# One Perceiver layer: cross-attention, GAT-style self-attention and top-2 expert feed-forward

A Trainium2 kernel in Tile, and a series of changes to it. Each change is traced through the code, then its result is given.

At the checked sizes D = 512, T = 64, NT = 512 (four row tiles), E = 8 and the expert hidden width is 2048, so one weight panel is 8 KB per partition and an expert has twelve panels. The kernel runs cross-attention in `cross` and self-attention with routing in `selfa`. In `selfa` each token row is scattered to two places in the DRAM table `sorted_x`. In `ffn`, `block` multiplies 128 rows of one expert by panels that rotate through `early` (3 slots) and `late` (13 slots), stores to `sorted_y`, and repeats under `tc.If` while the expert holds more rows; the last loop gathers two rows per token. Tile derives every semaphore from the recorded accesses to tiles, DRAM tables included, and a slot passes on only after all accessors of its former tile.

## The inputs

The reference program's inputs, by name, type and shape:

~~~text
x: float32 [8, 64, 512]
ctx_1024: float32 [8, 1601, 512]
L0_xattn_Wq: float32 [512, 512]
L0_xattn_bq: float32 [512]
L0_xattn_Wk: float32 [512, 512]
L0_xattn_bk: float32 [512]
L0_xattn_Wv: float32 [512, 512]
L0_xattn_bv: float32 [512]
L0_xattn_Wo: float32 [512, 512]
L0_xattn_bo: float32 [512]
L0_attn_Wl: float32 [512, 512]
L0_attn_Wr: float32 [512, 512]
L0_attn_att_l: float32 [1, 64]
L0_attn_att_r: float32 [1, 64]
L0_attn_Wf: float32 [512, 512]
L0_attn_ln_gamma: float32 [512]
L0_attn_ln_beta: float32 [512]
L0_ffn_router_w: float32 [8, 512]
L0_ffn_router_b: float32 [8]
L0_ffn_w1: float32 [8, 4096, 512]
L0_ffn_b1: float32 [8, 4096]
L0_ffn_w2: float32 [8, 512, 2048]
L0_ffn_b2: float32 [8, 512]
~~~

## The kernel

This version passes the check below.

~~~python
import math
from contextlib import ExitStack
import concourse.bass as bass
import concourse.tile as tile
from concourse import mybir
from concourse.masks import make_identity
from concourse._compat import with_exitstack
F32 = mybir.dt.float32
AF = mybir.ActivationFunctionType
ALU = mybir.AluOpType
AX = mybir.AxisListType
PSUM = bass.MemoryType.PSUM
P = 128
EPS = 1e-5
@with_exitstack
def tile_perceiver_layer(
    ctx: ExitStack,
    tc: tile.TileContext,
    x: bass.AP,
    context: bass.AP,
    wqT: bass.AP,
    bq: bass.AP,
    wk: bass.AP,
    bk: bass.AP,
    wvT: bass.AP,
    bv: bass.AP,
    woT: bass.AP,
    bo: bass.AP,
    wlT: bass.AP,
    wrT: bass.AP,
    att_l: bass.AP,
    att_r: bass.AP,
    wfT: bass.AP,
    ln_gamma: bass.AP,
    ln_beta: bass.AP,
    router_wT: bass.AP,
    router_b: bass.AP,
    w1: bass.AP,
    b1: bass.AP,
    w2: bass.AP,
    b2: bass.AP,
    out: bass.AP,
):
    nc = tc.nc
    B, T, D = x.shape
    S = context.shape[1]
    NT = B * T
    NTT = NT // P
    ND = D // P
    H = 8
    HD = D // H
    E = b2.shape[0]
    NP1 = w1.shape[1]
    NP2 = w2.shape[1]
    SB = 512
    NSB = -(-S // SB)
    SCALE = 1.0 / math.sqrt(D / 16)
    xf = x.flatten_outer_dims()
    outf = out.flatten_outer_dims()
    const = ctx.enter_context(tc.tile_pool(name="const", bufs=1))
    small = ctx.enter_context(tc.tile_pool(name="small", bufs=4))
    work = ctx.enter_context(tc.tile_pool(name="work", bufs=2))
    ident = const.tile([P, P], F32, name="ident")
    make_identity(nc, ident)
    eps = const.tile([P, 1], F32, name="eps")
    nc.vector.memset(eps, EPS)
    xs = const.tile([P, NTT, D], F32, name="xs")
    nc.sync.dma_start(out=xs, in_=xf.rearrange("(t p) d -> p t d", p=P))
    def load_cols(src, name):
        t = const.tile([P, src.shape[1]], F32, name=name)
        nc.scalar.dma_start(out=t, in_=src)
        return t
    def load_rows(src, name, pool=const):
        t = pool.tile([P, src.shape[0]], F32, name=name)
        nc.scalar.dma_start(out=t, in_=src.partition_broadcast(P))
        return t
    bq_sb = load_cols(bq, "bq_sb")
    bk_sb = load_cols(bk, "bk_sb")
    bv_sb = load_cols(bv, "bv_sb")
    b1_sb = load_cols(b1, "b1_sb")
    attl_sb = load_rows(att_l, "attl_sb")
    attr_sb = load_rows(att_r, "attr_sb")
    rb_sb = load_rows(router_b, "rb_sb")
    b2_sb = const.tile([E, D], F32, name="b2_sb")
    nc.scalar.dma_start(out=b2_sb, in_=b2)
    rw_sb = const.tile([P, ND, E], F32, name="rw_sb")
    nc.scalar.dma_start(out=rw_sb, in_=router_wT)
    same = const.tile([P, P], F32, name="same")
    nc.gpsimd.memset(same, 0.0)
    for i in range(P // T):
        nc.gpsimd.memset(same[i * T : (i + 1) * T, i * T : (i + 1) * T], 1.0)
    stacked = const.tile([P, T], F32, name="stacked")
    nc.vector.tensor_tensor(stacked, ident[:, 0:T], ident[:, T : 2 * T], ALU.add)
    before = const.tile([P, E, E], F32, name="before")
    nc.gpsimd.memset(before, 0.0)
    for e in range(1, E):
        nc.gpsimd.memset(before[:, e, 0:e], 1.0)
    tri = const.tile([P, P], F32, name="tri")
    nc.gpsimd.memset(tri, 1.0)
    nc.gpsimd.affine_select(
        out=tri, in_=tri, pattern=[[1, P]], compare_op=ALU.is_gt, fill=0.0, base=0,
        channel_multiplier=-1,
    )
    ones = const.tile([P, P], F32, name="ones")
    nc.gpsimd.memset(ones, 1.0)
    first = const.tile([P, E], F32, name="first")
    for e in range(E):
        nc.gpsimd.memset(first[:, e : e + 1], float(e * NT))
    masks = const.tile([P, NTT, E], F32, name="masks")
    place = const.tile([P, NTT, 2], mybir.dt.int32, name="place")
    weight = const.tile([P, NTT, 2], F32, name="weight")
    counts = const.tile([1, E], mybir.dt.int32, name="counts")
    dram = ctx.enter_context(tc.tile_pool(name="dram", bufs=1, space=bass.MemoryType.DRAM))
    sorted_x = dram.tile([E * NT, D], F32, name="sorted_x")
    sorted_y = dram.tile([E * NT, D], F32, name="sorted_y")
    NPAN = NP1 + NP2
    PAN = w1.shape[4]
    EARLY, LATE = 3, 13
    early = ctx.enter_context(tc.tile_pool(name="early", bufs=EARLY))
    panels = {}
    def load_panel(n, pool):
        e, i = divmod(n, NPAN)
        t = pool.tile([P, PAN], F32, tag="panel", name="panel")
        src = w1[e, i, :, 0, :] if i < NP1 else w2[e, i - NP1].rearrange("p c d -> p (c d)")
        nc.sync.dma_start(out=t, in_=src)
        panels[n] = t
    def layernorm(dst, src):
        stats = small.tile([P, 6], F32, tag="stats", name="stats")
        mv = small.tile([P, 2], F32, tag="mv", name="mv")
        rstd = small.tile([P, 1], F32, tag="rstd", name="rstd")
        nc.vector.bn_stats(out=stats, in_=src)
        nc.vector.bn_aggr(out=mv, in_=stats)
        nc.scalar.activation(rstd, mv[:, 1:2], AF.Sqrt, bias=eps)
        nc.vector.reciprocal(rstd, rstd)
        nc.vector.tensor_scalar(dst, src, mv[:, 0:1], rstd, ALU.subtract, ALU.mult)
    with ExitStack() as attn:
        wide_const = attn.enter_context(tc.tile_pool(name="wide_const", bufs=1))
        hT = wide_const.tile([P, ND, NT], F32, name="hT")
        xr = wide_const.tile([P, NTT, D], F32, name="xr")
        bo_sb = load_rows(bo, "bo_sb", wide_const)
        gamma_sb = load_rows(ln_gamma, "gamma_sb", wide_const)
        beta_sb = load_rows(ln_beta, "beta_sb", wide_const)
        wpool = attn.enter_context(tc.tile_pool(name="wpool", bufs=3))
        ps = attn.enter_context(tc.tile_pool(name="ps", bufs=2, space=PSUM))
        def load_weight(src, eng):
            t = wpool.tile([P, ND, D], F32, tag="w", name="w")
            eng.dma_start(out=t, in_=src.rearrange("(k p) e -> p k e", p=P))
            return t
        def transpose_tile(dst, src, t):
            tr = ps.tile([P, ND, P], F32, tag="tr", name="tr")
            for k in range(ND):
                nc.tensor.transpose(tr[:, k, :], src[:, k * P : (k + 1) * P], ident)
            nc.vector.tensor_copy(dst[:, :, t * P : (t + 1) * P], tr)
        def project_T(dst, w, src, bias):
            for m in range(ND):
                mm = ps.tile([P, NT], F32, tag="mm", name="mm", bufs=3)
                for k in range(ND):
                    nc.tensor.matmul(
                        mm,
                        w[:, k, m * P : (m + 1) * P],
                        src[:, k, :],
                        start=(k == 0),
                        stop=(k == ND - 1),
                    )
                if bias is None:
                    nc.vector.tensor_copy(dst[:, m, :], mm)
                else:
                    nc.scalar.activation(
                        dst[:, m, :], mm, AF.Identity, bias=bias[:, m : m + 1]
                    )
        def project(w, src, t):
            mm = ps.tile([P, D], F32, tag="mm", name="mm", bufs=3)
            for k in range(ND):
                nc.tensor.matmul(
                    mm,
                    src[:, k, t * P : (t + 1) * P],
                    w[:, k, :],
                    start=(k == 0),
                    stop=(k == ND - 1),
                )
            return mm
        with ExitStack() as cross:
            cpool = cross.enter_context(tc.tile_pool(name="cpool", bufs=7))
            tpool = cross.enter_context(tc.tile_pool(name="tpool", bufs=2))
            one = cross.enter_context(tc.tile_pool(name="one", bufs=1))
            wq_sb = load_weight(wqT, nc.sync)
            wk_sb = load_weight(wk, nc.sync)
            wv_sb = load_weight(wvT, nc.gpsimd)
            wo_sb = load_weight(woT, nc.gpsimd)
            for t in range(NTT):
                xn = work.tile([P, D], F32, tag="xn", name="xn")
                layernorm(xn, xs[:, t, :])
                transpose_tile(hT, xn, t)
            qT = one.tile([P, ND, NT], F32, tag="qT", name="qT")
            project_T(qT, wq_sb, hT, bq_sb)
            qkT = one.tile([P, ND, NT], F32, tag="qkT", name="qkT")
            project_T(qkT, wk_sb, qT, None)
            qb = one.tile([P, NTT], F32, tag="qb", name="qb")
            qb_ps = ps.tile([P, NTT], F32, tag="sc", name="qb_ps")
            for t in range(NTT):
                for k in range(ND):
                    nc.tensor.matmul(
                        qb_ps[:, t : t + 1],
                        qT[:, k, t * P : (t + 1) * P],
                        bk_sb[:, k : k + 1],
                        start=(k == 0),
                        stop=(k == ND - 1),
                    )
            nc.vector.tensor_scalar(qb, qb_ps, SCALE, None, ALU.mult)
            for t in range(NTT):
                cs = {}
                for j in range(NSB):
                    n = min(SB, S - j * SB)
                    for i in range(2):
                        src = context[2 * t + i, j * SB : j * SB + n, :]
                        if n == SB:
                            c = cpool.tile([P, SB // P, D], F32, tag="c", name="c")
                            nc.sync.dma_start(
                                out=c, in_=src.rearrange("(c p) d -> p c d", p=P)
                            )
                        else:
                            assert n <= P
                            c = cpool.tile([P, 1, D], F32, tag="cl", name="cl", bufs=3)
                            nc.sync.dma_start(out=c[:n, 0, :], in_=src)
                        cs[j, i] = c
                sc = one.tile([P, S], F32, tag="sc", name="sc")
                mx = small.tile([P, NSB], F32, tag="mx", name="mx")
                for j in range(NSB):
                    n = min(SB, S - j * SB)
                    cT = []
                    for i in range(2):
                        ct = tpool.tile([P, ND, SB], F32, tag="cT", name="cT")
                        for k in range(ND):
                            tr = ps.tile([P, SB], F32, tag="tr", name="tr")
                            for c in range(-(-n // P)):
                                w = min(P, n - c * P)
                                nc.tensor.transpose(
                                    tr[:, c * P : c * P + w],
                                    cs[j, i][:w, c, k * P : (k + 1) * P],
                                    ident[:w, :w],
                                )
                            if k % 2:
                                nc.scalar.copy(ct[:, k, :n], tr[:, :n])
                            else:
                                nc.vector.tensor_copy(ct[:, k, :n], tr[:, :n])
                        cT.append(ct)
                    sc_ps = ps.tile([P, SB], F32, tag="sc", name="sc_ps")
                    for k in range(ND):
                        for i in range(2):
                            r = t * P + i * T
                            nc.tensor.matmul(
                                sc_ps[i * T : (i + 1) * T, :n],
                                qkT[:, k, r : r + T],
                                cT[i][:, k, :n],
                                start=(k == 0),
                                stop=(k == ND - 1),
                            )
                    blk = sc[:, j * SB : j * SB + n]
                    nc.scalar.activation(
                        blk, sc_ps[:, :n], AF.Identity, bias=qb[:, t : t + 1], scale=SCALE
                    )
                    nc.vector.tensor_reduce(mx[:, j : j + 1], blk, AX.X, ALU.max)
                nmax = small.tile([P, 1], F32, tag="nmax", name="nmax")
                nc.vector.tensor_reduce(nmax, mx, AX.X, ALU.max, negate=True)
                ssum = small.tile([P, 1], F32, tag="ssum", name="ssum")
                nc.scalar.activation(sc, sc, AF.Exp, bias=nmax, accum_out=ssum)
                rsum = small.tile([P, 1], F32, tag="rsum", name="rsum")
                nc.vector.reciprocal(rsum, ssum)
                av = ps.tile([P, D], F32, tag="mm", name="av", bufs=3)
                for j in range(NSB):
                    n = min(SB, S - j * SB)
                    nch = -(-n // P)
                    tr = ps.tile([P, SB // P, P], F32, tag="tr", name="tr")
                    for c in range(nch):
                        w = min(P, n - c * P)
                        s0 = j * SB + c * P
                        nc.tensor.transpose(tr[:w, c, :], sc[:, s0 : s0 + w], ident)
                    pT = tpool.tile([P, SB // P, P], F32, tag="pT", name="pT")
                    w = min(P, n)
                    nc.vector.tensor_copy(pT[:w, :nch, :], tr[:w, :nch, :])
                    for c in range(nch):
                        for i in range(2):
                            nc.tensor.matmul(
                                av[i * T : (i + 1) * T, :],
                                pT[:w, c, i * T : (i + 1) * T],
                                cs[j, i][:w, c, :],
                                start=(j == 0 and c == 0),
                                stop=(j == NSB - 1 and c == nch - 1),
                            )
                avg = work.tile([P, D], F32, tag="xn", name="avg")
                nc.vector.tensor_scalar(avg, av, rsum, None, ALU.mult)
                transpose_tile(hT, avg, t)
                if t < 2:
                    zeros = one.tile([P, D], F32, tag="zeros", name="zeros")
                    nc.gpsimd.tensor_scalar(zeros, avg, 0.0, 0.0, ALU.is_equal, ALU.mult)
                    for e in range(E):
                        nc.gpsimd.dma_start(
                            out=(sorted_x, sorted_y)[t][e * NT : (e + 1) * NT, :].rearrange(
                                "(j p) d -> p j d", p=P
                            ),
                            in_=zeros.unsqueeze(1).to_broadcast([P, NTT, D]),
                        )
                if t == 2:
                    for n in range(EARLY):
                        load_panel(n, early)
            vT = one.tile([P, ND, NT], F32, tag="qT", name="vT")
            project_T(vT, wv_sb, hT, bv_sb)
            for t in range(NTT):
                mm = project(wo_sb, vT, t)
                nc.gpsimd.tensor_tensor(xs[:, t, :], xs[:, t, :], bo_sb, ALU.add)
                nc.vector.tensor_tensor(xs[:, t, :], mm, xs[:, t, :], ALU.add)
        with ExitStack() as selfa:
            one = selfa.enter_context(tc.tile_pool(name="selfone", bufs=1))
            wide = selfa.enter_context(tc.tile_pool(name="wide", bufs=2))
            probs = [one.tile([P, H, P], F32, tag=f"probs{i}", name=f"probs{i}") for i in range(2)]
            for pr in probs:
                nc.gpsimd.memset(pr, 0.0)
            wl_sb = load_weight(wlT, nc.gpsimd)
            wr_sb = load_weight(wrT, nc.gpsimd)
            wf_sb = load_weight(wfT, nc.gpsimd)
            hs = one.tile([P, NTT, D], F32, tag="hs", name="hs")
            scattered = []
            for t in range(NTT):
                layernorm(hs[:, t, :], xs[:, t, :])
                transpose_tile(hT, hs[:, t, :], t)
            def half_score(dst, f, att):
                lk = wide.tile([P, H, HD], F32, tag="lk", name="lk")
                nc.vector.scalar_tensor_tensor(lk, f, 0.01, f, ALU.mult, ALU.max)
                nc.vector.tensor_tensor(
                    lk, lk, att.unsqueeze(1).to_broadcast([P, H, HD]), ALU.mult
                )
                nc.vector.tensor_reduce(dst, lk, AX.X, ALU.add)
            def per_head(a):
                return a.unsqueeze(2).to_broadcast([a.shape[0], H, T])
            for t in range(NTT):
                fl = wide.tile([P, H, HD], F32, tag="fl", name="fl")
                fr = wide.tile([P, H, HD], F32, tag="fr", name="fr")
                nc.scalar.copy(fl.rearrange("p h d -> p (h d)"), project(wl_sb, hT, t))
                nc.scalar.copy(fr.rearrange("p h d -> p (h d)"), project(wr_sb, hT, t))
                sl = small.tile([P, H], F32, tag="sl", name="sl")
                sr = small.tile([P, H], F32, tag="sr", name="sr")
                half_score(sl, fl, attl_sb)
                half_score(sr, fr, attr_sb)
                dg = wide.tile([P, H, T], F32, tag="dg", name="dg")
                nc.vector.tensor_tensor(
                    dg,
                    stacked.unsqueeze(1).to_broadcast([P, H, T]),
                    per_head(sr),
                    ALU.mult,
                )
                srb = ps.tile([P, H, T], F32, tag="sc", name="srb")
                nc.tensor.matmul(srb, same, dg, start=True, stop=True)
                score = wide.tile([P, H, T], F32, tag="score", name="score")
                nc.vector.tensor_tensor(score, srb, per_head(sl), ALU.add)
                mx = small.tile([P, H], F32, tag="mxh", name="mxh")
                nc.vector.tensor_reduce(mx, score, AX.X, ALU.max)
                nc.vector.tensor_tensor(score, score, per_head(mx), ALU.subtract)
                nc.scalar.activation(score, score, AF.Exp)
                ssum = small.tile([P, H], F32, tag="sumh", name="sumh")
                nc.vector.tensor_reduce(ssum, score, AX.X, ALU.add)
                nc.vector.reciprocal(ssum, ssum)
                pr = probs[t % 2]
                for i in range(P // T):
                    r = slice(i * T, (i + 1) * T)
                    nc.vector.tensor_tensor(
                        pr[r, :, i * T : (i + 1) * T],
                        score[r],
                        per_head(ssum[r, :]),
                        ALU.mult,
                    )
                prT = wide.tile([P, H, P], F32, tag="prT", name="prT")
                for g in range(2):
                    tr = ps.tile([P, H // 2, P], F32, tag="tr", name="tr")
                    for c in range(H // 2):
                        nc.tensor.transpose(tr[:, c, :], pr[:, g * (H // 2) + c, :], ident)
                    nc.scalar.copy(prT[:, g * (H // 2) : (g + 1) * (H // 2), :], tr)
                sa_ps = ps.tile([P, ND, P], F32, tag="mm", name="sa_ps", bufs=3)
                for h in range(H):
                    r = (h % 2) * HD
                    nc.tensor.matmul(
                        sa_ps[r : r + HD, h // 2, :],
                        fr[:, h, :],
                        prT[:, h, :],
                        start=True,
                        stop=True,
                    )
                saT = wide.tile([P, ND, P], F32, tag="saT", name="saT")
                nc.scalar.copy(saT, sa_ps)
                y = wide.tile([P, D], F32, tag="y", name="y")
                nc.vector.tensor_tensor(y, project(wf_sb, saT, 0), hs[:, t, :], ALU.add)
                layernorm(y, y)
                nc.gpsimd.tensor_tensor(y, y, gamma_sb, ALU.mult)
                nc.gpsimd.tensor_tensor(y, y, beta_sb, ALU.add)
                nc.vector.tensor_tensor(xs[:, t, :], xs[:, t, :], y, ALU.add)
                xn = xr[:, t, :]
                layernorm(xn, xs[:, t, :])
                tr = ps.tile([P, ND, P], F32, tag="tr", name="tr")
                for k in range(ND):
                    nc.tensor.transpose(tr[:, k, :], xn[:, k * P : (k + 1) * P], ident)
                rT = wide.tile([P, ND, P], F32, tag="rT", name="rT")
                nc.vector.tensor_copy(rT, tr)
                lg_ps = ps.tile([P, E], F32, tag="sc", name="lg_ps")
                for k in range(ND):
                    nc.tensor.matmul(
                        lg_ps, rT[:, k, :], rw_sb[:, k, :], start=(k == 0), stop=(k == ND - 1)
                    )
                lg = small.tile([P, E], F32, tag="lg", name="lg")
                nc.vector.tensor_tensor(lg, lg_ps, rb_sb, ALU.add)
                full = [P, E, E]
                above = small.tile(full, F32, tag="above", name="above")
                equal = small.tile(full, F32, tag="equal", name="equal")
                other = lg.unsqueeze(1).to_broadcast(full)
                mine = lg.unsqueeze(2).to_broadcast(full)
                nc.vector.tensor_tensor(above, other, mine, ALU.is_gt)
                nc.vector.tensor_tensor(equal, other, mine, ALU.is_equal)
                nc.vector.tensor_tensor(equal, equal, before, ALU.mult)
                nc.vector.tensor_tensor(above, above, equal, ALU.add)
                rank = small.tile([P, E], F32, tag="rank", name="rank")
                nc.vector.tensor_reduce(rank, above, AX.X, ALU.add)
                nc.vector.tensor_scalar(masks[:, t, :], rank, 1.5, None, ALU.is_lt)
                pos = ps.tile([P, E], F32, tag="sc", name="pos")
                for u in range(t + 1):
                    nc.tensor.matmul(
                        pos, tri if u == t else ones, masks[:, u, :], start=(u == 0), stop=(u == t)
                    )
                picks = small.tile([P, 2, E], F32, tag="picks", name="picks")
                nc.vector.tensor_scalar(picks[:, 0, :], rank, 0.5, None, ALU.is_lt)
                nc.vector.tensor_scalar(picks[:, 1, :], rank, 1.0, None, ALU.is_equal)
                top = small.tile([P, 1], F32, tag="top", name="top")
                nc.vector.tensor_reduce(top, lg, AX.X, ALU.max, negate=True)
                told = small.tile([P, 2, E], F32, tag="told", name="told")
                nc.scalar.activation(told[:, 1, :], lg, AF.Exp, bias=top)
                nc.vector.tensor_tensor(told[:, 1, :], told[:, 1, :], masks[:, t, :], ALU.mult)
                norm = small.tile([P, 1], F32, tag="norm", name="norm")
                nc.vector.tensor_reduce(norm, told[:, 1, :], AX.X, ALU.add)
                nc.vector.reciprocal(norm, norm)
                nc.vector.tensor_scalar(told[:, 1, :], told[:, 1, :], norm, None, ALU.mult)
                nc.vector.tensor_tensor(told[:, 0, :], pos, first, ALU.add)
                both = small.tile([P, 2, 2, E], F32, tag="both", name="both")
                nc.vector.tensor_tensor(
                    both,
                    picks.unsqueeze(2).to_broadcast([P, 2, 2, E]),
                    told.unsqueeze(1).to_broadcast([P, 2, 2, E]),
                    ALU.mult,
                )
                found = small.tile([P, 2, 2], F32, tag="found", name="found")
                nc.vector.tensor_reduce(found, both, AX.X, ALU.add)
                nc.vector.tensor_copy(place[:, t, :], found[:, :, 0])
                nc.vector.tensor_copy(weight[:, t, :], found[:, :, 1])
                for c in range(2):
                    scattered.append(
                        nc.gpsimd.indirect_dma_start(
                            out=sorted_x,
                            out_offset=bass.IndirectOffsetOnAxis(ap=place[:, t, c : c + 1], axis=0),
                            in_=xn,
                            in_offset=None,
                        )
                    )
                tg = ps.tile([E, P], F32, tag="tr", name="tg")
                nc.tensor.transpose(tg, told[:, 1, :], ident)
                gT = small.tile([E, P], F32, tag="gT", name="gT")
                nc.scalar.copy(gT, tg)
                mm = ps.tile([P, D], F32, tag="mm", name="mm", bufs=3)
                nc.tensor.matmul(mm, gT, b2_sb, start=True, stop=True)
                nc.vector.tensor_tensor(xs[:, t, :], mm, xs[:, t, :], ALU.add)
            cnt = ps.tile([1, E], F32, tag="sc", name="cnt")
            for t in range(NTT):
                nc.tensor.matmul(
                    cnt, ones[:, 0:1], masks[:, t, :], start=(t == 0), stop=(t == NTT - 1)
                )
            nc.vector.tensor_copy(counts, cnt)
    with ExitStack() as ffn:
        late = ffn.enter_context(tc.tile_pool(name="late", bufs=LATE))
        rows = ffn.enter_context(tc.tile_pool(name="rows", bufs=2))
        cols = ffn.enter_context(tc.tile_pool(name="cols", bufs=2))
        gpool = ffn.enter_context(tc.tile_pool(name="gpool", bufs=2))
        tps = ffn.enter_context(tc.tile_pool(name="tps", bufs=2, space=PSUM))
        hps = ffn.enter_context(tc.tile_pool(name="hps", bufs=3, space=PSUM))
        ops = ffn.enter_context(tc.tile_pool(name="ops", bufs=2, space=PSUM))
        PC = PAN // (2 * ND * P)
        NC1 = NP1 * PC
        NC2 = NC1 // NP2
        NB = NT // P
        engines = [mybir.EngineType.PE, mybir.EngineType.Activation, mybir.EngineType.DVE, mybir.EngineType.SP]
        def load_rows_of(e):
            r = rows.tile([P, NB, D], F32, tag="r", name="r")
            nc.scalar.dma_start(
                out=r, in_=sorted_x[e * NT : (e + 1) * NT, :].rearrange("(j p) d -> p j d", p=P)
            )
            return r
        def turn(r, j):
            tr = tps.tile([P, ND, P], F32, tag="t", name="t")
            for k in range(ND):
                nc.tensor.transpose(tr[:, k, :], r[:, j, k * P : (k + 1) * P], ident)
            xT = cols.tile([P, ND, P], F32, tag="xT" if j else "x0", name="xT", bufs=3 if j else 2)
            nc.vector.tensor_copy(xT, tr)
            return xT
        def block(e, j, xT, r):
            g = gpool.tile([P, NC1, P], F32, tag="g", name="g")
            for n in range(NC1):
                w = panels[e * NPAN + n // PC].rearrange(
                    "p (k h c) -> p k h c", k=ND, h=2
                )
                h = hps.tile([P, 2, P], F32, tag="h", name="h")
                for half in range(2):
                    for k in range(ND):
                        nc.tensor.matmul(
                            h[:, half, :],
                            w[:, k, half, (n % PC) * P : (n % PC + 1) * P],
                            xT[:, k, :],
                            start=(k == 0),
                            stop=(k == ND - 1),
                        )
                col = e * 2 * NC1 + n
                nc.scalar.activation(
                    g[:, n, :], h[:, 0, :], AF.Silu, bias=b1_sb[:, col : col + 1]
                )
                nc.vector.scalar_tensor_tensor(
                    g[:, n, :],
                    h[:, 1, :],
                    b1_sb[:, col + NC1 : col + NC1 + 1],
                    g[:, n, :],
                    ALU.add,
                    ALU.mult,
                )
            ahead = turn(r, j + 1) if j + 1 < NB else None
            o = ops.tile([P, D], F32, tag="o", name="o")
            for n in range(NC1):
                w = panels[e * NPAN + NP1 + n // NC2].rearrange("p (c d) -> p c d", c=NC2)
                nc.tensor.matmul(
                    o, g[:, n, :], w[:, n % NC2, :], start=(n == 0), stop=(n == NC1 - 1)
                )
            y = work.tile([P, D], F32, tag="y", name="y")
            nc.scalar.copy(y, o)
            nc.scalar.dma_start(out=sorted_y[e * NT + j * P : e * NT + (j + 1) * P, :], in_=y)
            if j + 1 < NB:
                with tc.If(held[e] > (j + 1) * P):
                    block(e, j + 1, ahead, r)
        held = [
            nc.values_load(counts[0:1, e : e + 1], engines=engines, min_val=0, max_val=NT)
            for e in range(E)
        ]
        asked = EARLY
        r = load_rows_of(0)
        xT = turn(r, 0)
        for e in range(E):
            while asked < min(E * NPAN, e * NPAN + EARLY + LATE):
                load_panel(asked, early if asked % (EARLY + LATE) < EARLY else late)
                asked += 1
            r_next = load_rows_of(e + 1) if e + 1 < E else None
            xT_next = turn(r_next, 0) if e + 1 < E else None
            block(e, 0, xT, r)
            r, xT = r_next, xT_next
        for t in range(NTT):
            for c in range(2):
                y = rows.tile([P, D], F32, tag="back", name="back", bufs=4)
                nc.gpsimd.indirect_dma_start(
                    out=y,
                    out_offset=None,
                    in_=sorted_y,
                    in_offset=bass.IndirectOffsetOnAxis(ap=place[:, t, c : c + 1], axis=0),
                )
                nc.vector.scalar_tensor_tensor(
                    xs[:, t, :], y, weight[:, t, c : c + 1], xs[:, t, :], ALU.mult, ALU.add
                )
            nc.sync.dma_start(out=outf[t * P : (t + 1) * P, :], in_=xs[:, t, :])
def _layout(v):
    import numpy as np
    a = {k: np.asarray(x) for k, x in v.items()}
    def cols(b):
        return b.reshape(-1, P).T
    w1, w2 = a["L0_ffn_w1"], a["L0_ffn_w2"]
    E, H2, D = w1.shape
    hid = H2 // 2
    w1p = w1.reshape(E, 2, hid // 256, 256, D // P, P).transpose(0, 2, 5, 4, 1, 3)
    w1p = w1p.reshape(E, hid // 256, P, 1, -1)
    w2p = w2.reshape(E, D, hid // 512, 4, P).transpose(0, 2, 4, 3, 1)
    rw = a["L0_ffn_router_w"].T.reshape(D // P, P, E).transpose(1, 0, 2)
    laid = {
        "x": a["x"],
        "context": a["ctx_1024"],
        "wqT": a["L0_xattn_Wq"].T,
        "bq": cols(a["L0_xattn_bq"]),
        "wk": a["L0_xattn_Wk"],
        "bk": cols(a["L0_xattn_bk"]),
        "wvT": a["L0_xattn_Wv"].T,
        "bv": cols(a["L0_xattn_bv"]),
        "woT": a["L0_xattn_Wo"].T,
        "bo": a["L0_xattn_bo"],
        "wlT": a["L0_attn_Wl"].T,
        "wrT": a["L0_attn_Wr"].T,
        "att_l": a["L0_attn_att_l"].reshape(-1),
        "att_r": a["L0_attn_att_r"].reshape(-1),
        "wfT": a["L0_attn_Wf"].T,
        "ln_gamma": a["L0_attn_ln_gamma"],
        "ln_beta": a["L0_attn_ln_beta"],
        "router_wT": rw,
        "router_b": a["L0_ffn_router_b"],
        "w1": w1p,
        "b1": cols(a["L0_ffn_b1"]),
        "w2": w2p,
        "b2": a["L0_ffn_b2"],
    }
    return {k: np.ascontiguousarray(x) for k, x in laid.items()}
def kernel(**inputs):
    import concourse.bacc as _bacc
    import concourse.tile as _tile
    from concourse import mybir as _mybir
    from concourse.bass_utils import run_bass_kernel_spmd as _run
    nc = _bacc.Bacc("TRN2", target_bir_lowering=False, num_devices=1)
    arrays, args = {}, []
    for name, a in _layout(inputs).items():
        arrays[f"in_{name}_dram"] = a
        args.append(
            nc.dram_tensor(
                f"in_{name}_dram", a.shape, _mybir.dt.from_np(a.dtype), kind="ExternalInput"
            ).ap()
        )
    shape = inputs["x"].shape
    args.append(nc.dram_tensor("out_0_dram", shape, F32, kind="ExternalOutput").ap())
    with _tile.TileContext(nc) as tc:
        tile_perceiver_layer(tc, *args)
    r = _run(nc, [arrays], core_ids=[0])
    return r.results[0]["out_0_dram"]
~~~

## The check

Each version is built for the chip and then run in the instruction-level simulator with its race detector on. The run must end, and the outputs must be finite and agree with the reference within bounds. A version can fail by a data race (a PSUM bank conflict among them), a semaphore race, a deadlock, NaN or inf, wrong values, a read of memory that it has not written, or a refusal by the build. The simulator fills memory that was never written with NaN and refuses most reads of bytes that still belong to an earlier tile. Tile gives a tile its slot at its first write; tiles of one tag take their slots in the order in which the code first writes them, while other ready work may be reordered; a deadlock over slots is found when the kernel is built.

## Change 1, to the kernel above

~~~diff
--- before.py
+++ after.py
@@ -124,6 +124,8 @@
         src = w1[e, i, :, 0, :] if i < NP1 else w2[e, i - NP1].rearrange("p c d -> p (c d)")
         nc.sync.dma_start(out=t, in_=src)
         panels[n] = t
+    for n in range(EARLY):
+        load_panel(n, early)
     def layernorm(dst, src):
         stats = small.tile([P, 6], F32, tag="stats", name="stats")
         mv = small.tile([P, 2], F32, tag="mv", name="mv")
@@ -140,6 +142,14 @@
         bo_sb = load_rows(bo, "bo_sb", wide_const)
         gamma_sb = load_rows(ln_gamma, "gamma_sb", wide_const)
         beta_sb = load_rows(ln_beta, "beta_sb", wide_const)
+        zeros = wide_const.tile([P, D], F32, name="zeros")
+        nc.gpsimd.memset(zeros, 0.0)
+        for e in range(E):
+            for table in (sorted_x, sorted_y):
+                nc.gpsimd.dma_start(
+                    out=table[e * NT : (e + 1) * NT, :].rearrange("(j p) d -> p j d", p=P),
+                    in_=zeros.unsqueeze(1).to_broadcast([P, NTT, D]),
+                )
         wpool = attn.enter_context(tc.tile_pool(name="wpool", bufs=3))
         ps = attn.enter_context(tc.tile_pool(name="ps", bufs=2, space=PSUM))
         def load_weight(src, eng):
@@ -290,19 +300,6 @@
                 avg = work.tile([P, D], F32, tag="xn", name="avg")
                 nc.vector.tensor_scalar(avg, av, rsum, None, ALU.mult)
                 transpose_tile(hT, avg, t)
-                if t < 2:
-                    zeros = one.tile([P, D], F32, tag="zeros", name="zeros")
-                    nc.gpsimd.tensor_scalar(zeros, avg, 0.0, 0.0, ALU.is_equal, ALU.mult)
-                    for e in range(E):
-                        nc.gpsimd.dma_start(
-                            out=(sorted_x, sorted_y)[t][e * NT : (e + 1) * NT, :].rearrange(
-                                "(j p) d -> p j d", p=P
-                            ),
-                            in_=zeros.unsqueeze(1).to_broadcast([P, NTT, D]),
-                        )
-                if t == 2:
-                    for n in range(EARLY):
-                        load_panel(n, early)
             vT = one.tile([P, ND, NT], F32, tag="qT", name="vT")
             project_T(vT, wv_sb, hT, bv_sb)
             for t in range(NTT):
~~~

The change moves the first EARLY panel loads ahead of the attention phases and zero-fills sorted_x and sorted_y from a memset tile in wide_const instead of inside the cross-attention loop. Two things are to be checked: whether the fills cover both tables and land before the scatters and block's stores, and whether wide_const with zeros fits in SBUF beside the cross and selfa pools.

The `memset` writes `zeros`, and 8 · 2 DMAs read it, each covering 512 rows as 128 partitions by `NTT` = 4 rows. Together they write all 4096 rows of `sorted_x` and of `sorted_y`. The scatters name `sorted_x` as `out` and `block` stores to `sorted_y`; both come later in the code and overlap the fills, so Tile makes them wait for the fills' completion semaphores. The Trainium skill's page "DMA: Bandwidth & Descriptors" says a shared queue would not give that order, but the completion wait does. `load_rows_of` therefore finds zeros in the rows that no token reached.

The three early loads fill three slots once, and `asked = EARLY` continues at panel 3. Panel 16 takes panel 0's slot after expert 0's reads.

`wide_const` grows from 22 to 24 KB while `one` in `cross` loses its 2 KB `zeros`, so the sum in `cross` is unchanged. In `selfa` the sum becomes 157.53 KB of about 208 KB. `wide_const` closes with `attn`, so `ffn` is unchanged, and every pool fits.

Verdict: it passes the check.

Result: the version passed the check.

## Change 2, to the kernel above

~~~diff
--- before.py
+++ after.py
@@ -471,13 +471,14 @@
             nc.vector.tensor_copy(counts, cnt)
     with ExitStack() as ffn:
         late = ffn.enter_context(tc.tile_pool(name="late", bufs=LATE))
-        rows = ffn.enter_context(tc.tile_pool(name="rows", bufs=2))
+        rows = ffn.enter_context(tc.tile_pool(name="rows", bufs=6))
         cols = ffn.enter_context(tc.tile_pool(name="cols", bufs=2))
         gpool = ffn.enter_context(tc.tile_pool(name="gpool", bufs=2))
         tps = ffn.enter_context(tc.tile_pool(name="tps", bufs=2, space=PSUM))
         hps = ffn.enter_context(tc.tile_pool(name="hps", bufs=3, space=PSUM))
         ops = ffn.enter_context(tc.tile_pool(name="ops", bufs=2, space=PSUM))
         PC = PAN // (2 * ND * P)
+        PW = PC * P
         NC1 = NP1 * PC
         NC2 = NC1 // NP2
         NB = NT // P
~~~

The change raises the rows pool from two buffers to six and defines a name PW that no later line uses. Two things are to be checked: whether rows, with six slots for tag r and four for tag back, fits in SBUF beside the other pools open in ffn, and whether each r tile keeps its slot until the last turn that reads it.

`rows` carries two tags. Tag `r` is `[P, NB, D]` F32 with `NB` = 4, 8 KB, and takes the pool's `bufs`, now six slots: 48 KB. Tag `back` is `[P, D]`, 2 KB, and keeps its own `bufs=4`: 8 KB. The pool asks for 56 KB per partition.

When `rows` opens, `const` holds 14.53 KB, `small` 7, `work` 8, `early` 3 · 8 = 24 and `late` 13 · 8 = 104, which is 157.53 KB. SBUF has about 208 KB usable per partition, so 50.47 KB remain. That is less than 56 KB, and the build refuses `rows`, before `cols` and `gpool` are considered.

`load_rows_of` writes eight `r` tiles, one per expert. The readers of a tile are `turn(r, 0)` and the `turn(r, j + 1)` calls in `block`, up to `j + 1` = 3. The seventh tile would take the first one's slot, which is released after all these readers, so the slots are kept long enough. `PW` names a number that nothing uses. Only the size of `rows` decides.

Verdict: the build refuses it.

Result: the version was refused by the build.

~~~text
ValueError: Not enough space for pool "rows" with 56 kb per partition, max_allocated=0 in MemoryType.SB. There was 50.3125 kb per partition left
  Pool allocated at kernel.py:474
  line 623, in kernel: tile_perceiver_layer(tc, *args)
~~~

## Change 3, on top of change 1

~~~diff
--- before.py
+++ after.py
@@ -113,6 +113,13 @@
     dram = ctx.enter_context(tc.tile_pool(name="dram", bufs=1, space=bass.MemoryType.DRAM))
     sorted_x = dram.tile([E * NT, D], F32, name="sorted_x")
     sorted_y = dram.tile([E * NT, D], F32, name="sorted_y")
+    zeros = const.tile([P, D], F32, name="zeros")
+    nc.gpsimd.memset(zeros, 0.0)
+    for e in range(E):
+        nc.gpsimd.dma_start(
+            out=sorted_x[e * NT : (e + 1) * NT, :].rearrange("(j p) d -> p j d", p=P),
+            in_=zeros.unsqueeze(1).to_broadcast([P, NTT, D]),
+        )
     NPAN = NP1 + NP2
     PAN = w1.shape[4]
     EARLY, LATE = 3, 13
@@ -142,14 +149,6 @@
         bo_sb = load_rows(bo, "bo_sb", wide_const)
         gamma_sb = load_rows(ln_gamma, "gamma_sb", wide_const)
         beta_sb = load_rows(ln_beta, "beta_sb", wide_const)
-        zeros = wide_const.tile([P, D], F32, name="zeros")
-        nc.gpsimd.memset(zeros, 0.0)
-        for e in range(E):
-            for table in (sorted_x, sorted_y):
-                nc.gpsimd.dma_start(
-                    out=table[e * NT : (e + 1) * NT, :].rearrange("(j p) d -> p j d", p=P),
-                    in_=zeros.unsqueeze(1).to_broadcast([P, NTT, D]),
-                )
         wpool = attn.enter_context(tc.tile_pool(name="wpool", bufs=3))
         ps = attn.enter_context(tc.tile_pool(name="ps", bufs=2, space=PSUM))
         def load_weight(src, eng):
~~~

The change moves zeros from wide_const to const, issues the sorted_x fill right after the tables are allocated, and no longer fills sorted_y. Two things are to be checked: whether every row of sorted_y that the final gathers read has been written by block, and whether const, which now holds zeros to the end of the kernel, fits in SBUF beside the ffn pools.

`place` is `first`, which is e · 512, plus `pos`, the count of earlier tokens with the same expert. An index into expert e therefore lies at an offset q below `held[e]`. `block(e, 0, ...)` always stores offsets 0 to 127, and `block` with `j + 1` runs under `held[e] > (j + 1) * P`. For any q below `held[e]`, each nested condition up to q // 128 is true, so the row that a gather names has been stored. The missing fill of `sorted_y` takes away no addressed row.

`zeros` is `[P, D]` F32, 2 KB, and `const` stays open to the end, where the version it starts from freed the tile with `wide_const`. `const` grows from 14.53 to 16.53 KB. In `ffn` it stands beside `small` 7, `work` 8, `early` 24, `late` 104, `rows` 24 and `cols` 10: 193.53 KB. About 208 KB are usable, so 14.47 KB remain. `gpool` needs two slots of `[P, 16, P]` F32, 16 KB, and the build refuses it.

Verdict: the build refuses it.

Result: the version was refused by the build.

~~~text
ValueError: Not enough space for pool "gpool" with 16 kb per partition, max_allocated=0 in MemoryType.SB. There was 14.3125 kb per partition left
  Pool allocated at kernel.py:472
  line 618, in kernel: tile_perceiver_layer(tc, *args)
~~~

## Change 4, to the kernel above

~~~diff
--- before.py
+++ after.py
@@ -140,6 +140,14 @@
         bo_sb = load_rows(bo, "bo_sb", wide_const)
         gamma_sb = load_rows(ln_gamma, "gamma_sb", wide_const)
         beta_sb = load_rows(ln_beta, "beta_sb", wide_const)
+        zeros = wide_const.tile([P, D], F32, name="zeros")
+        nc.gpsimd.memset(zeros, 0.0)
+        for e in range(E):
+            for table in (sorted_x, sorted_y):
+                nc.gpsimd.dma_start(
+                    out=table[e * NT : (e + 1) * NT, :].rearrange("(j p) d -> p j d", p=P),
+                    in_=zeros.unsqueeze(1).to_broadcast([P, NTT, D]),
+                )
         wpool = attn.enter_context(tc.tile_pool(name="wpool", bufs=3))
         ps = attn.enter_context(tc.tile_pool(name="ps", bufs=2, space=PSUM))
         def load_weight(src, eng):
~~~

The change adds a memset zeros tile in wide_const and zero-fills sorted_x and sorted_y from it before cross-attention, while the fills inside the loop remain. Two things are to be checked: whether both fills of each table are ordered before the scatters into sorted_x and block's stores to sorted_y, and whether wide_const with zeros fits in SBUF beside the cross and selfa pools.

The new loop issues sixteen DMAs from a `memset` tile and writes all 4096 rows of both tables. In the cross-attention loop `t = 0` fills `sorted_x` again and `t = 1` fills `sorted_y`, eight DMAs each. The second fill overlaps the first, the scatters overlap both fills of `sorted_x`, and `block`'s stores overlap both fills of `sorted_y`. Each is a later write to the same DRAM tile, so Tile makes it wait for the earlier completions. The two `zeros` tiles live in different pools, and after the loop's assignment no line reads the outer one through the name.

In `cross` the sum is `const` 14.53, `small` 7, `work` 8, `early` 24, `wide_const` 24, `wpool` 24, `cpool` 56 + 6, `tpool` 20 and `one` 18.03 plus `sc`: 201.56 KB plus 4 bytes per context row. That stays under about 208 KB for the 1601 rows of `ctx_1024`, at about 207.8 KB. `selfa` reaches 157.53 KB. `wide_const` closes before `ffn`, whose sum stays 207.53 KB.

Verdict: it passes the check.

Result: the version passed the check.

## Change 5, to the kernel above

~~~diff
--- before.py
+++ after.py
@@ -124,6 +124,8 @@
         src = w1[e, i, :, 0, :] if i < NP1 else w2[e, i - NP1].rearrange("p c d -> p (c d)")
         nc.sync.dma_start(out=t, in_=src)
         panels[n] = t
+    for n in range(EARLY):
+        load_panel(n, early)
     def layernorm(dst, src):
         stats = small.tile([P, 6], F32, tag="stats", name="stats")
         mv = small.tile([P, 2], F32, tag="mv", name="mv")
~~~

The change loads the first EARLY panels into early right after load_panel is defined, while the same loads at t == 2 remain. Two things are to be checked: whether the first three tiles of tag panel give up their slots so that the second three can be written, and whether panels names, for every read in block, a tile that still holds its data.

`early` has three slots of tag `panel`. The new loop writes three tiles there, and the loop at `t == 2`, reached because `NTT` is 4, writes three more. Nothing reads the first three: `block` looks in `panels` only in `ffn`, after `panels[n] = t` has replaced the entries. Their only accessors are their own loads on the sync queue, which depend on nothing later. Each slot is released when its load completes, and the second load then takes it. No wait points forward, so no circle forms, and `early` stays at 24 KB.

For expert 0, `panels[0]` to `panels[2]` name the second tiles, and panels 3 to 15 go to the thirteen slots of `late`. Each matmul waits for the completion of its panel's DMA. Panel n reuses the slot of panel n − 16. Before `block(e, ...)` the loads reach at most 12e + 15, so the replaced panel is at most 12e − 1, which belongs to an expert already passed. Its readers precede the release, so every tile that `block` reads still holds its data.

Verdict: it passes the check.

Result: the version passed the check.
